# A change to a kernel

A Trainium2 kernel in raw Bass. Each change is traced through the code before it is run; then its result is given, and at the end why.

## The inputs

From the reference program:

~~~python
kernel_name = 'mk_cond_resid_d2_seqx_r2_6278c0'
_drawn_inputs = setup_inputs
def setup_inputs(seed: int=0):
    np.random.seed(seed)
    _w = jnp.asarray
    def _rec_inputs():
        import jax
        import jax.numpy as jnp
        _rk = jax.random.key(seed)
        x = -7.109e-05 + 0.9999 * jax.random.normal(jax.random.fold_in(_rk, 1), (32, 128, 2048), jnp.float32)
        _lenS = 128 - jax.random.randint(jax.random.fold_in(_rk, 7), (32,), 0, max(1, 128 // 4) + 1, jnp.int32)
        _lenS2 = 128 - jax.random.randint(jax.random.fold_in(_rk, 8), (32,), 0, max(1, 128 // 4) + 1, jnp.int32)
        itok_B_0_15 = jax.random.randint(jax.random.fold_in(_rk, 11), (32,), 0, 16, jnp.int32)
        itok_B_3_7 = jax.random.randint(jax.random.fold_in(_rk, 12), (32,), 3, 8, jnp.int32)
        return (x, itok_B_0_15, itok_B_3_7)
    x, itok_B_0_15, itok_B_3_7 = _rec_inputs()
    def _L0_cond_setup():
        import jax, jax.numpy as jnp
        import numpy as np
        B, C, T = (64, 128, 2048)
        S, D = (16, 128)
        key = jax.random.key(seed)
        k1, k2, k3 = jax.random.split(key, 3)
        x = jax.random.normal(k1, (B, C, T), dtype=jnp.float32)
        condition = jax.random.randint(k2, (B,), 0, S, dtype=jnp.int64)
        bound = float(np.sqrt(6.0 / C))
        weights = jax.random.uniform(k3, (S, C, D), dtype=jnp.float32, minval=-bound, maxval=bound)
        return {'x': x, 'condition': condition, 'weights': weights}
    _L0_cond_all = _L0_cond_setup()
    _L0_cond_in = {k: v for k, v in _L0_cond_all.items() if k in ('weights',)}
    del _L0_cond_all
    def _L1_cond_setup():
        import jax, jax.numpy as jnp
        import numpy as np
        MAX_LORAS, OUT, IN = (8, 2048, 2048)
        B, S = (4, 1024)
        key = jax.random.key(seed)
        k1, k2, k3 = jax.random.split(key, 3)
        x = jax.random.normal(k1, (B, S, IN), dtype=jnp.float32)
        weight = jax.random.normal(k2, (MAX_LORAS, OUT, IN), dtype=jnp.float32) * 0.02
        adapter_ids = jax.random.randint(k3, (B,), 0, MAX_LORAS, dtype=jnp.int32)
        return {'x': x, 'weight': weight, 'adapter_ids': adapter_ids}
    _L1_cond_all = _L1_cond_setup()
    _L1_cond_in = {k: v for k, v in _L1_cond_all.items() if k in ('weight',)}
    del _L1_cond_all
    return {'x': x, 'itok_B_0_15': itok_B_0_15, 'itok_B_3_7': itok_B_3_7, 'L0_cond_weights': _L0_cond_in['weights'], 'L1_cond_weight': _L1_cond_in['weight']}
def setup_inputs(seed=0):
    import zlib
    import numpy as np
    out = dict(_drawn_inputs(seed))
    spreads = {}
    factors = {}
    for name, (base, spread) in spreads.items():
        noise = np.random.default_rng([zlib.crc32(name.encode()), seed]).standard_normal(out[name].shape)
        drawn = base * np.exp(spread * noise) if base else spread * noise
        out[name] = jnp.asarray(drawn.astype(out[name].dtype))
    for name, factor in factors.items():
        out[name] = (out[name] * factor).astype(out[name].dtype)
    return out
~~~

## The kernel

This version passes the check below.

~~~python
from contextlib import ExitStack
import concourse.bass as bass
from concourse import mybir
F32 = mybir.dt.float32
F32R = mybir.dt.float32r
I32 = mybir.dt.int32
ALU = mybir.AluOpType
COPY = mybir.ActivationFunctionType.Copy
AX_X = mybir.AxisListType.X
ds = bass.ds
P = 128
B = 32
T = 2048
NC = 512
CHUNKS = T // NC
STEPS = CHUNKS * B
KB = T // P
SQ = 32
QUAD = P // SQ
PIECES = 4
KP = KB // PIECES
PF = SQ * KP
XF = T // QUAD
OA = NC // SQ
WBUF = KB * NC
HALF = KP * NC // 2
RAMP = 4
AHEAD = 2
UP, DOWN = (0, 1), (2, 3)
XQ = T // PIECES
EXPERTS = 8
MAXQ = 32
DMA = 16
def build(nc, x, cond, adapter, w0, w1, out):
    ctx = ExitStack()
    with ctx:
        def sb(name, shape, dt=F32):
            return ctx.enter_context(nc.sbuf_tensor(name, shape, dt))
        def ps(name, shape):
            return ctx.enter_context(nc.psum_tensor(name, shape, F32))
        def sem(name):
            return ctx.enter_context(nc.semaphore(name))
        w_high = sb("w_high", [P, 2 * WBUF], F32R)
        w_low = sb("w_low", [P, 2 * WBUF], F32R)
        w_nat = [sb(f"w_nat{s}", [P, OA * PF]) for s in range(2)]
        w_turn = [sb(f"w_turn{s}", [P, KP * NC]) for s in range(2)]
        x_nat = sb("x_nat", [P, QUAD * XF])
        x_turn = sb("x_turn", [P, KB * P])
        x_high = [sb(f"x_high{s}", [P, KB * P], F32R) for s in range(2)]
        x_low = [sb(f"x_low{s}", [P, KB * P], F32R) for s in range(2)]
        z_raw = sb("z_raw", [P, NC])
        z_high = sb("z_high", [P, NC], F32R)
        z_low = sb("z_low", [P, NC], F32R)
        a_full = [sb(f"a_full{s}", [P, P]) for s in range(2)]
        a_high = sb("a_high", [P, P], F32R)
        a_low = sb("a_low", [P, P], F32R)
        out_sb = [sb(f"out_sb{s}", [P, NC]) for s in range(2)]
        ident = sb("ident", [P, P])
        chunk_seq, counting, key_row, not_before, at_step, own, before, before_group, hot = (
            x_turn[:, i * P:(i + 1) * P] for i in range(9))
        by_group = hot[:, 0:2 * MAXQ]
        grid = x_turn[:, 9 * P:9 * P + EXPERTS * B].rearrange("p (e b) -> p e b", b=B)
        has = x_turn[:, 11 * P:11 * P + EXPERTS * B].rearrange("p (e b) -> p e b", b=B)
        small = x_turn[:, 13 * P:15 * P]
        counts, score, expert_no = (small[:, i * EXPERTS:(i + 1) * EXPERTS] for i in range(3))
        from_last, other, place, in_first, order = (small[:, 32 + i * B:32 + (i + 1) * B] for i in range(5))
        lead = small[0:1, 32 + 5 * B:32 + 5 * B + 8]
        part_i = sb("part_i", [P, 1], I32)
        seq_i = sb("seq_i", [P, 1], I32)
        quad_i = sb("quad_i", [P, 1], I32)
        ids_row = sb("ids_row", [P, B], I32)
        cond_i = sb("cond_i", [P, 1], I32)
        expert_i = sb("expert_i", [P, 1], I32)
        best_i = sb("best_i", [P, 1], I32)
        first_e = sb("first_e", [P, 1], I32)
        cols = sb("cols", [P, 16])
        COLS = ["seq", "cond", "result", "group", "first_row", "first_eye", "one",
                "quad", "key", "group_key", "rank", "start", "first", "row", "next_group", "expert"]
        def col(first, last=None):
            return cols[:, COLS.index(first):COLS.index(last or first) + 1]
        SEQ, COND, RESULT, GROUP = range(4)
        step_tab = sb("step_tab", [4, STEPS + 2], I32)
        buffer_tab = sb("buffer_tab", [4, STEPS + 2], I32)
        ROW, EYE, FIRST = range(3)
        group_tab = sb("group_tab", [3, 2 * MAXQ + 2], I32)
        first_row_tab = sb("first_row_tab", [1, 1], I32)
        first_seq_tab = sb("first_seq_tab", [1, 8], I32)
        z_ps = [ps(f"z_ps{s}", [P, NC]) for s in range(RAMP)]
        out_ps = ps("out_ps", [P, NC])
        group_ps, group_tab_ps, step_ps = z_ps[1][:, 0:1], z_ps[1][0:3, P:P + 2 * MAXQ], z_ps[0][0:4, 0:STEPS]
        ids_loaded = sem("ids_loaded")
        own_loaded = sem("own_loaded")
        consts_made = sem("consts_made")
        sort_step = sem("sort_step")
        sort_mm = sem("sort_mm")
        first_known = sem("first_known")
        tables_made = sem("tables_made")
        w_loaded = [sem(f"w_loaded{s}") for s in range(2)]
        w_diag = sem("w_diag")
        w_half_turned = sem("w_half_turned")
        w_turned = sem("w_turned")
        w_rounded = sem("w_rounded")
        w_ready = sem("w_ready")
        xq_loaded = [sem(f"xq_loaded{s}") for s in range(RAMP)]
        xq_turned = sem("xq_turned")
        xq_high_made = sem("xq_high_made")
        xq_split = sem("xq_split")
        x_loaded = sem("x_loaded")
        x_turned = sem("x_turned")
        x_high_made = sem("x_high_made")
        x_split = sem("x_split")
        a_loaded = [sem(f"a_loaded{s}") for s in range(2)]
        a_ready = sem("a_ready")
        a_high_made = sem("a_high_made")
        a_split = sem("a_split")
        gemm_done = sem("gemm_done")
        z_copied = sem("z_copied")
        z_split = sem("z_split")
        out_made = sem("out_made")
        out_copied = sem("out_copied")
        out_stored = [sem(f"out_stored{s}") for s in range(2)]
        ramp_high = [x_high[0][:], x_high[1][:]] + [w_high[:, WBUF + s * T:WBUF + (s + 1) * T] for s in (2, 3)]
        ramp_low = [x_low[0][:], x_low[1][:]] + [w_low[:, WBUF + s * T:WBUF + (s + 1) * T] for s in (2, 3)]
        block = ctx.enter_context(nc.Block())
        def by_step(eng, row, t, most, tab=step_tab):
            return eng.value_load(tab[row:row + 1, ds(t, 1)], min_val=0, max_val=most)
        def of_group(eng, row, q, most, least=0):
            return eng.value_load(group_tab[row:row + 1, ds(q, 1)], min_val=least, max_val=most)
        def count_groups(eng):
            return by_step(eng, GROUP, STEPS - 1, MAXQ - 1) + 1
        def load_sequence(eng, b):
            for j in range(QUAD):
                eng.dma_start(x_nat[j * SQ:(j + 1) * SQ, :].rearrange("p (a f) -> p a f", a=QUAD),
                              x[ds(b, 1), :, j * XF:(j + 1) * XF].rearrange("o (a p) f -> p (o a) f", p=SQ))\
                    .then_inc(x_loaded, DMA)
        rows = w1.rearrange("e o i -> (e o) i")
        def first_row(eng):
            return eng.value_load(first_row_tab[:], min_val=0, max_val=rows.shape[0] - NC)
        def first_seq(eng, s):
            return eng.value_load(first_seq_tab[:, s:s + 1], min_val=0, max_val=B - 1)
        def load_piece(eng, m, row, quads):
            chunk = rows[ds(row, NC), :].rearrange("(a p) i -> p a i", p=SQ)
            for j in quads:
                i0 = j * XF + m * PF
                eng.dma_start(w_nat[m % 2][j * SQ:(j + 1) * SQ, :].rearrange("p (a f) -> p a f", f=PF),
                              chunk[:, :, i0:i0 + PF]).then_inc(w_loaded[m % 2], DMA)
        def load_x_quarter(eng, m, s, b, quads):
            for j in quads:
                i0 = j * XF + m * PF
                eng.dma_start(x_nat[j * SQ:(j + 1) * SQ, s * XQ:(s + 1) * XQ].rearrange("p (a f) -> p a f", a=QUAD),
                              x[ds(b, 1), :, i0:i0 + PF].rearrange("o (a p) f -> p (o a) f", p=SQ))\
                    .then_inc(xq_loaded[s], DMA)
        @block.sync
        def _(sp):
            sp.dma_start(ids_row[:], adapter.partition_broadcast(P)).then_inc(ids_loaded, DMA)
            sp.dma_start(cond_i[:], bass.AP(cond.tensor, 0, [[0, CHUNKS], [1, B], [1, 1]])).then_inc(own_loaded, DMA)
            sp.dma_start(expert_i[:], bass.AP(adapter.tensor, 0, [[0, CHUNKS], [1, B], [1, 1]])).then_inc(own_loaded, DMA)
            sp.wait_ge(first_known, 1)
            row0 = first_row(sp)
            load_piece(sp, 0, row0, UP)
            sp.wait_ge(first_known, 2)
            seqs = {}
            for s in (0, 2):
                seqs[s] = first_seq(sp, s)
                load_x_quarter(sp, 0, s, seqs[s], UP + DOWN)
            for m in range(1, PIECES):
                sp.wait_ge(w_turned, m + 1)
                load_piece(sp, m, row0, UP + DOWN)
                for s in (0, 2):
                    sp.wait_ge(xq_turned, (m - 1) * RAMP + s + 1)
                    load_x_quarter(sp, m, s, seqs[s], UP + DOWN)
            sp.wait_ge(tables_made, 2)
            row1 = of_group(sp, ROW, 1, rows.shape[0] - NC)
            for i in range(AHEAD):
                b = by_step(sp, SEQ, RAMP + i, B - 1)
                for m in range(PIECES):
                    if i == 0:
                        sp.wait_ge(xq_turned, (PIECES - 1) * RAMP + m + 1)
                    else:
                        sp.wait_ge(x_turned, 2 * (RAMP + i - 1) + m // 2 + 1)
                    load_x_quarter(sp, m, m, b, UP + DOWN)
                sp.wait_ge(w_turned, PIECES + i + 1)
                load_piece(sp, i, row1, UP + DOWN)
            for m in range(AHEAD, PIECES):
                sp.wait_ge(w_turned, PIECES + m + 1)
                load_piece(sp, m, row1, UP + DOWN)
            with sp.Fori(2, count_groups(sp)) as q:
                row = of_group(sp, ROW, q, rows.shape[0] - NC)
                for m in range(PIECES):
                    sp.wait_ge(w_turned, q * PIECES + m + 1)
                    load_piece(sp, m, row, UP + DOWN)
        @block.gpsimd
        def _(pool):
            pool.sem_inc(x_split, 2 * RAMP)
            nc.gpsimd.iota(grid, [[1, EXPERTS], [0, B]], channel_multiplier=0,
                           allow_small_or_imprecise_dtypes=True).then_inc(consts_made, 1)
            nc.gpsimd.iota(expert_no, [[1, EXPERTS]], channel_multiplier=0,
                           allow_small_or_imprecise_dtypes=True).then_inc(consts_made, 1)
            nc.gpsimd.iota(from_last, [[-1, B]], base=B, channel_multiplier=0,
                           allow_small_or_imprecise_dtypes=True).then_inc(consts_made, 1)
            nc.gpsimd.memset(ident[:], 0.0).then_inc(consts_made, 1)
            nc.gpsimd.iota(chunk_seq.rearrange("p (c b) -> p c b", b=B), [[512, CHUNKS], [1, B]], channel_multiplier=0,
                           allow_small_or_imprecise_dtypes=True).then_inc(consts_made, 1)
            nc.gpsimd.iota(counting, [[1, P]], channel_multiplier=0,
                           allow_small_or_imprecise_dtypes=True).then_inc(consts_made, 1)
            nc.gpsimd.iota(part_i[:], [[0, 1]], channel_multiplier=1).then_inc(consts_made, 1)
            pool.wait_ge(consts_made, 4)
            nc.gpsimd.affine_select(out=ident[:], in_=ident[:], compare_op=ALU.not_equal, fill=1.0, base=0,
                                    pattern=[[-1, P]], channel_multiplier=1).then_inc(consts_made, 1)
            pool.wait_ge(consts_made, CONSTS)
            def x_rest(t, s, halves=(0, 1)):
                for h in halves:
                    half = slice(h * T // 2, (h + 1) * T // 2)
                    pool.wait_ge(x_high_made, t * 2 + (h + 1))
                    nc.gpsimd.tensor_tensor(x_low[s][:, half], x_turn[:, half], x_high[s][:, half], ALU.subtract)\
                        .then_inc(x_split, 1)
            def z_rest(t):
                pool.wait_ge(z_copied, 2 * t + 2)
                nc.gpsimd.tensor_tensor(z_low[:], z_raw[:], z_high[:], ALU.subtract).then_inc(z_split, 1)
            def add_eye(s, loads):
                pool.wait_ge(a_loaded[s], loads * DMA)
                nc.gpsimd.tensor_tensor(a_full[s][:], a_full[s][:], ident[:], ALU.add).then_inc(a_ready, 1)
            def a_rest(t, s):
                pool.wait_ge(a_high_made, t + 1)
                nc.gpsimd.tensor_tensor(a_low[:], a_full[s][:], a_high[:], ALU.subtract).then_inc(a_split, 1)
            for m in range(PIECES):
                for s in range(RAMP):
                    part = slice(m * XQ, (m + 1) * XQ)
                    pool.wait_ge(xq_high_made, m * RAMP + s + 1)
                    nc.gpsimd.tensor_tensor(ramp_low[s][:, part], x_turn[:, s * XQ:(s + 1) * XQ], ramp_high[s][:, part],
                                            ALU.subtract).then_inc(xq_split, 1)
                if m == 0:
                    add_eye(0, 1)
                if m == 1:
                    a_rest(0, 0)
                    add_eye(1, 1)
            z_rest(0)
            x_rest(4, 0, (0,))
            a_rest(1, 1)
            z_rest(1)
            x_rest(4, 0, (1,))
            add_eye(0, 2)
            a_rest(2, 0)
            z_rest(2)
            add_eye(1, 2)
            a_rest(3, 1)
            z_rest(3)
            x_rest(5, 1)
            add_eye(0, 3)
            a_rest(4, 0)
            with pool.Fori(RAMP // 2, STEPS // 2 - 1) as p:
                for s in (1, 0):
                    t = 2 * p + (2 - s)
                    z_rest(t - 1)
                    x_rest(t + 1, 1 - s)
                    add_eye(s, p + (2 - s))
                    a_rest(t, s)
            z_rest(STEPS - 2)
            add_eye(1, STEPS // 2)
            a_rest(STEPS - 1, 1)
        @block.scalar
        def _(act):
            act.sem_inc(out_copied, 1)
            act.sem_inc(x_loaded, (RAMP + AHEAD) * QUAD * DMA)
            act.sem_inc(x_high_made, 2 * RAMP)
            def load_x(t):
                load_sequence(act, by_step(act, SEQ, t, B - 1))
            def load_a(t, s):
                c = by_step(act, COND, t, w0.shape[0] - 1)
                act.dma_start(a_full[s][:], w0[ds(c, 1), :, :].rearrange("o c d -> (o c) d"))\
                    .then_inc(a_loaded[s], DMA)
            def take_x(t, s):
                for h in range(2):
                    half = slice(h * T // 2, (h + 1) * T // 2)
                    act.wait_ge(x_turned, t * 2 + (h + 1))
                    nc.scalar.activation(x_high[s][:, half], x_turn[:, half], COPY).then_inc(x_high_made, 1)
            def take_z(t, s, raw=True):
                act.wait_ge(gemm_done, t + 2)
                if raw:
                    nc.scalar.activation(z_raw[:], z_ps[s][:], COPY).then_inc(z_copied, 1)
                nc.scalar.activation(z_high[:], z_ps[s][:], COPY).then_inc(z_copied, 1)
            def take_out(t, s, stored):
                at = by_step(act, RESULT, t, B * P * T - NC)
                if stored is not None:
                    act.wait_ge(out_stored[s], stored * DMA)
                act.wait_ge(out_made, t + 1)
                nc.scalar.activation(out_sb[s][:], out_ps[:], COPY).then_inc(out_copied, 1)
                act.wait_ge(out_copied, t + 2)
                act.dma_start(bass.AP(out.tensor, at, [[T, P], [1, NC]]), out_sb[s][:]).then_inc(out_stored[s], DMA)
            def take_a(t, s):
                act.wait_ge(a_ready, t + 1)
                nc.scalar.activation(a_high[:], a_full[s][:], COPY).then_inc(a_high_made, 1)
            def beside(t, s, stored, more=True):
                take_z(t - 1, 1 - s)
                if more:
                    take_x(t + 1, 1 - s)
                    load_x(t + 2)
                    act.wait_ge(a_split, t)
                    load_a(t + 1, 1 - s)
                take_out(t - 1, 1 - s, stored)
                take_a(t, s)
            act.wait_ge(consts_made, CONSTS)
            nc.scalar.activation(out_sb[0][:, 0:1], ident[:, 0:1], COPY)
            act.wait_ge(first_known, 1)
            load_piece(act, 0, first_row(act), DOWN)
            act.wait_ge(first_known, 2)
            seqs = {}
            for s in (1, 3):
                seqs[s] = first_seq(act, s)
                load_x_quarter(act, 0, s, seqs[s], DOWN + UP)
            def round_w(m, h):
                if h == 0:
                    act.wait_ge(w_half_turned, m + 1)
                else:
                    act.wait_ge(w_turned, m + 3)
                at = m * KP * NC + h * HALF
                nc.scalar.activation(w_high[:, at:at + HALF], w_turn[m % 2][:, h * HALF:(h + 1) * HALF], COPY)\
                    .then_inc(w_rounded, 1)
            def round_x_quarter(m, s):
                act.wait_ge(xq_turned, m * RAMP + s + 1)
                nc.scalar.activation(ramp_high[s][:, m * XQ:(m + 1) * XQ], x_turn[:, s * XQ:(s + 1) * XQ], COPY)\
                    .then_inc(xq_high_made, 1)
            for m in range(PIECES):
                round_w(m, 0)
                round_x_quarter(m, 0)
                round_w(m, 1)
                for s in range(1, RAMP):
                    round_x_quarter(m, s)
                    if s in seqs and m < PIECES - 1:
                        load_x_quarter(act, m + 1, s, seqs[s], DOWN + UP)
                if m == 0:
                    act.wait_ge(tables_made, 2)
                    load_a(0, 0)
                    load_a(1, 1)
                if m == 1:
                    take_a(0, 0)
                if m == 2:
                    act.wait_ge(a_split, 1)
                    load_a(2, 0)
            take_z(0, 0)
            take_x(4, 0)
            take_out(0, 0, None)
            take_a(1, 1)
            act.wait_ge(out_made, 1)
            take_z(1, 1)
            act.wait_ge(a_split, 2)
            load_a(3, 1)
            take_out(1, 1, None)
            take_a(2, 0)
            act.wait_ge(out_made, 2)
            take_z(2, 2)
            take_x(5, 1)
            load_x(6)
            act.wait_ge(a_split, 3)
            load_a(4, 0)
            take_out(2, 0, 1)
            take_a(3, 1)
            act.wait_ge(out_made, 3)
            take_z(3, 3)
            act.wait_ge(a_split, 4)
            load_a(5, 1)
            take_out(3, 1, 1)
            take_a(4, 0)
            with act.Fori(RAMP // 2, STEPS // 2 - 1) as p:
                beside(2 * p + 1, 1, p)
                beside(2 * p + 2, 0, p)
            beside(STEPS - 1, 1, STEPS // 2 - 1, more=False)
            take_z(STEPS - 1, 1, raw=False)
            take_out(STEPS - 1, 1, STEPS // 2 - 1)
            for s in range(2):
                act.wait_ge(out_stored[s], STEPS // 2 * DMA)
        @block.vector
        def _(dve):
            done = [0]
            def link(instruction):
                done[0] += 1
                instruction.then_inc(sort_step, 1)
                dve.wait_ge(sort_step, done[0])
            dve.sem_inc(w_turned, 2)
            dve.sem_inc(x_turned, 2 * RAMP)
            nc.vector.memset(cols[:], 0.0).then_inc(sort_step, 1)
            nc.vector.memset(step_tab[:], 0).then_inc(sort_step, 1)
            done[0] = 2
            dve.wait_ge(consts_made, CONSTS)
            nc.vector.tensor_scalar(seq_i[:], part_i[:], B - 1, None, ALU.bitwise_and).then_inc(sort_step, 1)
            nc.vector.tensor_scalar(quad_i[:], part_i[:], P - B, None, ALU.bitwise_and).then_inc(sort_step, 1)
            done[0] += 2
            dve.wait_ge(sort_step, done[0])
            nc.vector.tensor_copy(col("seq"), seq_i[:]).then_inc(sort_step, 1)
            nc.vector.tensor_copy(col("quad"), quad_i[:]).then_inc(sort_step, 1)
            nc.vector.tensor_scalar(col("result"), quad_i[:], float(NC // B), None, ALU.mult).then_inc(sort_step, 1)
            nc.vector.memset(col("one"), 1.0).then_inc(sort_step, 1)
            done[0] += 4
            dve.wait_ge(sort_step, done[0])
            link(nc.vector.scalar_tensor_tensor(out=col("result"), in0=col("seq"), scalar=float(P * T),
                                                in1=col("result"), op0=ALU.mult, op1=ALU.add))
            dve.wait_ge(ids_loaded, DMA)
            link(nc.vector.tensor_tensor(has, ids_row[:].unsqueeze(1).to_broadcast([P, EXPERTS, B]), grid, ALU.is_equal))
            link(nc.vector.tensor_reduce(counts, has, AX_X, ALU.add))
            link(nc.vector.scalar_tensor_tensor(out=score, in0=counts, scalar=float(EXPERTS), in1=expert_no,
                                                op0=ALU.mult, op1=ALU.add))
            link(nc.vector.tensor_reduce(best_i[:], score, AX_X, ALU.max))
            link(nc.vector.tensor_scalar(first_e[:], best_i[:], EXPERTS - 1, None, ALU.bitwise_and))
            nc.vector.tensor_scalar(first_row_tab[:], first_e[0:1, :], T.bit_length() - 1, None, ALU.logical_shift_left)\
                .then_inc(first_known, 1)
            link(nc.vector.tensor_tensor(in_first, ids_row[:], first_e[:].to_broadcast([P, B]), ALU.is_equal))
            link(nc.vector.tensor_tensor(order, in_first, from_last, ALU.mult))
            link(nc.vector.max(lead, order[0:1, :]))
            nc.vector.tensor_scalar(first_seq_tab[:], lead, -1.0, float(B), ALU.mult, ALU.add).then_inc(first_known, 1)
            link(nc.vector.tensor_tensor(other, ids_row[:], first_e[:].to_broadcast([P, B]), ALU.not_equal))
            link(nc.vector.scalar_tensor_tensor(out=place, in0=ids_row[:], scalar=1.0, in1=other,
                                                op0=ALU.add, op1=ALU.mult))
            link(nc.vector.scalar_tensor_tensor(
                out=key_row.rearrange("p (c b) -> p c b", b=B),
                in0=place.unsqueeze(1).to_broadcast([P, CHUNKS, B]), scalar=float(B),
                in1=chunk_seq.rearrange("p (c b) -> p c b", b=B), op0=ALU.mult, op1=ALU.add))
            link(nc.vector.tensor_tensor(own, key_row, ident[:], ALU.mult))
            link(nc.vector.reduce_sum(col("key"), own, AX_X))
            nc.vector.tensor_scalar(before, key_row, col("key"), None, ALU.is_lt).then_inc(sort_step, 1)
            nc.vector.tensor_tensor(col("group_key"), col("key"), col("seq"), ALU.subtract).then_inc(sort_step, 1)
            nc.vector.tensor_scalar(not_before, key_row, col("key"), None, ALU.is_ge).then_inc(sort_step, 1)
            done[0] += 3
            dve.wait_ge(sort_step, done[0])
            nc.vector.tensor_scalar(before_group, key_row, col("group_key"), None, ALU.is_lt).then_inc(sort_step, 1)
            nc.vector.reduce_sum(col("rank"), before, AX_X).then_inc(sort_step, 1)
            done[0] += 2
            dve.wait_ge(sort_step, done[0])
            link(nc.vector.reduce_sum(col("start"), before_group, AX_X))
            link(nc.vector.tensor_tensor(col("first"), col("rank"), col("start"), ALU.is_equal))
            assert done[0] == RANKED
            nc.vector.tensor_scalar(at_step, counting, col("rank"), None, ALU.is_equal).then_inc(sort_step, 1)
            dve.wait_ge(own_loaded, 2 * DMA)
            nc.vector.tensor_copy(col("cond"), cond_i[:]).then_inc(sort_step, 1)
            nc.vector.tensor_copy(col("expert"), expert_i[:]).then_inc(sort_step, 1)
            nc.vector.tensor_scalar(col("row"), col("quad"), float(NC // B), None, ALU.mult).then_inc(sort_step, 1)
            nc.vector.tensor_tensor(col("first_eye"), col("quad"), col("first"), ALU.mult).then_inc(sort_step, 1)
            done[0] += 5
            dve.wait_ge(sort_step, done[0])
            link(nc.vector.scalar_tensor_tensor(out=col("row"), in0=col("expert"), scalar=float(T),
                                                in1=col("row"), op0=ALU.mult, op1=ALU.add))
            nc.vector.tensor_tensor(col("first_row"), col("row"), col("first"), ALU.mult).then_inc(sort_step, 1)
            dve.wait_ge(sort_mm, 1)
            nc.vector.tensor_scalar(col("group"), group_ps, -1.0, None, ALU.add).then_inc(sort_step, 1)
            nc.vector.tensor_copy(col("next_group"), group_ps).then_inc(sort_step, 1)
            done[0] += 3
            dve.wait_ge(sort_step, done[0])
            nc.vector.tensor_scalar(by_group[:, 0:MAXQ], counting[:, 0:MAXQ], col("group"), None,
                                    ALU.is_equal).then_inc(sort_step, 1)
            nc.vector.tensor_scalar(by_group[:, MAXQ:], counting[:, 0:MAXQ], col("next_group"), None,
                                    ALU.is_ge).then_inc(sort_step, 1)
            done[0] += 2
            assert done[0] == GROUPED
            dve.wait_ge(sort_mm, 2)
            nc.vector.tensor_copy(group_tab[:, 0:2 * MAXQ], group_tab_ps).then_inc(tables_made, 1)
            dve.wait_ge(sort_mm, 3)
            link(nc.vector.tensor_copy(step_tab[:, 0:STEPS], step_ps))
            nc.vector.tensor_scalar(buffer_tab[:], step_tab[:], 1, WBUF.bit_length() - 1, ALU.bitwise_and,
                                    ALU.logical_shift_left).then_inc(tables_made, 1)
            def add_identity(n, m, eye):
                squares = bass.AP(w_nat[m % 2], m * KP * PF, [[OA * PF, P], [PF + SQ, KP], [1, SQ]])
                one = ident[:, ds(eye, SQ)].unsqueeze(1).to_broadcast([P, KP, SQ])
                nc.vector.tensor_tensor(squares, squares, one, ALU.add).then_inc(w_diag, 1)
                dve.wait_ge(w_diag, n + 1)
            def turn(m, r0, r1):
                nat = w_nat[m % 2][:].rearrange("p (a r c) -> p r a c", r=KP, c=SQ)
                turned = w_turn[m % 2][:].rearrange("p (r a c) -> p r a c", r=KP, c=SQ)
                return nc.vector.transpose(turned[:, r0:r1], nat[:, r0:r1])
            def turn_x_by_quarters(i):
                for m in range(PIECES):
                    dve.wait_ge(xq_loaded[m], (PIECES + i + 1) * (QUAD * DMA))
                    if i == 0:
                        dve.wait_ge(xq_split, (PIECES - 1) * RAMP + m + 1)
                    else:
                        dve.wait_ge(x_split, 2 * (RAMP + i - 1) + m // 2 + 1)
                    part = slice(m * XQ, (m + 1) * XQ)
                    turned = nc.vector.transpose(x_turn[:, part].rearrange("p (k a c) -> p k a c", a=QUAD, c=SQ),
                                                 x_nat[:, part].rearrange("p (a k c) -> p k a c", a=QUAD, c=SQ))
                    if m % 2 == 1:
                        turned.then_inc(x_turned, 1)
            def turn_x(t, ahead):
                dve.wait_ge(x_loaded, t * (QUAD * DMA) + (ahead + 1) * (QUAD * DMA))
                for h in range(2):
                    blocks = slice(h * KB // 2, (h + 1) * KB // 2)
                    dve.wait_ge(x_split, t * 2 + (2 * ahead - 1 + h))
                    nc.vector.transpose(x_turn[:].rearrange("p (k a c) -> p k a c", a=QUAD, c=SQ)[:, blocks],
                                        x_nat[:].rearrange("p (a k c) -> p k a c", a=QUAD, c=SQ)[:, blocks])\
                        .then_inc(x_turned, 1)
            def turn_x_quarter(m, s):
                dve.wait_ge(xq_loaded[s], (m + 1) * (QUAD * DMA))
                if m > 0:
                    dve.wait_ge(xq_split, (m - 1) * RAMP + s + 1)
                part = slice(s * XQ, (s + 1) * XQ)
                nc.vector.transpose(x_turn[:, part].rearrange("p (k a c) -> p k a c", a=QUAD, c=SQ),
                                    x_nat[:, part].rearrange("p (a k c) -> p k a c", a=QUAD, c=SQ)).then_inc(xq_turned, 1)
            def low_half(m, h):
                at = m * KP * NC + h * HALF
                dve.wait_ge(w_rounded, 2 * m + h + 1)
                return nc.vector.tensor_tensor(w_low[:, at:at + HALF], w_turn[m % 2][:, h * HALF:(h + 1) * HALF],
                                               w_high[:, at:at + HALF], ALU.subtract)
            for m in range(PIECES):
                dve.wait_ge(w_loaded[m % 2], (m // 2 + 1) * (QUAD * DMA))
                add_identity(m, m, 0)
                if m >= 2:
                    dve.wait_ge(w_ready, m - 1)
                turn(m, 0, KP // 2).then_inc(w_half_turned, 1)
                turn_x_quarter(m, 0)
                turn(m, KP // 2, KP).then_inc(w_turned, 1)
                low_half(m, 0)
                turn_x_quarter(m, 1)
                low_half(m, 1).then_inc(w_ready, 1)
                turn_x_quarter(m, 2)
                turn_x_quarter(m, 3)
            def prepare(q, buf, eye, m):
                n = q * PIECES + m
                at = buf * WBUF + m * KP * NC
                high = w_high[:, at:at + KP * NC]
                low = w_low[:, at:at + KP * NC]
                dve.wait_ge(w_loaded[m % 2], (q * 2 + m // 2 + 1) * (QUAD * DMA))
                add_identity(n, m, eye)
                dve.wait_ge(w_ready, n - 1)
                turn(m, 0, KP).then_inc(w_turned, 1)
                dve.wait_ge(w_turned, n + 3)
                nc.vector.tensor_copy(high, w_turn[m % 2][:]).then_inc(w_rounded, 1)
                dve.wait_ge(w_rounded, n + PIECES + 1)
                nc.vector.tensor_tensor(low, w_turn[m % 2][:], high, ALU.subtract).then_inc(w_ready, 1)
            def turn_ahead(start, end):
                with dve.If(end > start):
                    with dve.Fori(start, end) as t:
                        turn_x(t, 2)
            def beside_first():
                eye = of_group(dve, EYE, 1, P - SQ)
                end = of_group(dve, FIRST, MAXQ + 1, STEPS - 1, RAMP)
                turn_x_by_quarters(0)
                prepare(1, 1, eye, 0)
                turn_x_by_quarters(1)
                prepare(1, 1, eye, 1)
                with dve.If(end > 4):
                    turn_x(4, 2)
                dve.wait_ge(gemm_done, 4)
                prepare(1, 1, eye, 2)
                with dve.If(end > 5):
                    turn_x(5, 2)
                dve.wait_ge(gemm_done, 5)
                prepare(1, 1, eye, 3)
                turn_ahead(6, end)
            def beside(q, buf):
                eye = of_group(dve, EYE, q + 1, P - SQ)
                start = of_group(dve, FIRST, q + MAXQ, STEPS - 1, RAMP)
                end = of_group(dve, FIRST, q + (MAXQ + 1), STEPS - 1, RAMP)
                dve.wait_ge(gemm_done, start + 1)
                for m in range(PIECES):
                    prepare(q + 1, buf, eye, m)
                    if m == 0:
                        turn_x(start, 2)
                    elif m < PIECES - 1:
                        with dve.If(end > start + m):
                            turn_x(start, m + 2)
                    else:
                        turn_ahead(start + m, end)
            beside_first()
            with dve.Fori(1, count_groups(dve) - 1, 2) as q:
                beside(q, 0)
                beside(q + 1, 1)
            last_start = of_group(dve, FIRST, count_groups(dve) + (MAXQ - 1), STEPS - 1, RAMP)
            turn_ahead(last_start, STEPS - 1)
            dve.wait_ge(z_copied, 2 * STEPS - 1)
            nc.vector.tensor_tensor(z_low[:], z_ps[1][:], z_high[:], ALU.subtract).then_inc(z_split, 1)
        @block.tensor
        def _(pe):
            pe.sem_inc(gemm_done, 1)
            pe.wait_ge(sort_step, RANKED)
            nc.tensor.matmul(group_ps, not_before, col("first"), start=True, stop=True).then_inc(sort_mm, 1)
            pe.wait_ge(sort_step, GROUPED)
            nc.tensor.matmul(group_tab_ps, col("first_row", "one"), by_group, start=True, stop=True).then_inc(sort_mm, 1)
            nc.tensor.matmul(step_ps, col("seq", "group"), at_step, start=True, stop=True).then_inc(sort_mm, 1)
            pe.wait_ge(tables_made, 2)
            def of_step(t):
                return by_step(pe, GROUP, t, MAXQ - 1), by_step(pe, GROUP, t, WBUF, buffer_tab)
            def high_passes(t, s, q, at, first=0, end=KB):
                for k in range(first, end):
                    if k % (KB // 2) == 0:
                        pe.wait_ge(x_high_made, t * 2 + (1 + 2 * k // KB))
                    if k % KP == 0:
                        pe.wait_ge(w_ready, q * PIECES + (k // KP + 1))
                    xs = x_high[s][:, k * P:(k + 1) * P]
                    nc.tensor.matmul(z_ps[s][:], xs, w_high[:, ds(at + k * NC, NC)], start=(k == 0), stop=False)
                    nc.tensor.matmul(z_ps[s][:], xs, w_low[:, ds(at + k * NC, NC)], start=False, stop=False)
            def low_pass(t, s, at):
                for k in range(KB):
                    if k % (KB // 2) == 0:
                        pe.wait_ge(x_split, t * 2 + (1 + 2 * k // KB))
                    xs = x_low[s][:, k * P:(k + 1) * P]
                    last = nc.tensor.matmul(z_ps[s][:], xs, w_high[:, ds(at + k * NC, NC)],
                                            start=False, stop=(k == KB - 1))
                last.then_inc(gemm_done, 1)
            def by_a(t, copies):
                pe.wait_ge(z_copied, copies)
                pe.wait_ge(a_split, t + 1)
                pe.wait_ge(out_copied, t + 1)
                nc.tensor.matmul(out_ps[:], a_high[:], z_high[:], start=True, stop=False)
                nc.tensor.matmul(out_ps[:], a_low[:], z_high[:], start=False, stop=False)
                pe.wait_ge(z_split, t + 1)
                nc.tensor.matmul(out_ps[:], a_high[:], z_low[:], start=False, stop=True).then_inc(out_made, 1)
            def step(t, s):
                q, at = of_step(t)
                high_passes(t, s, q, at)
                by_a(t - 1, t * 2)
                low_pass(t, s, at)
            def ramp_piece(m, s):
                ks = range(m * KP, (m + 1) * KP)
                pe.wait_ge(xq_high_made, m * RAMP + s + 1)
                for k in ks:
                    if k % (KP // 2) == 0:
                        pe.wait_ge(w_rounded, 2 * k // KP + 1)
                    nc.tensor.matmul(z_ps[s][:], ramp_high[s][:, k * P:(k + 1) * P], w_high[:, k * NC:(k + 1) * NC],
                                     start=(k == 0), stop=False)
                pe.wait_ge(xq_split, m * RAMP + s + 1)
                for k in ks:
                    nc.tensor.matmul(z_ps[s][:], ramp_low[s][:, k * P:(k + 1) * P], w_high[:, k * NC:(k + 1) * NC],
                                     start=False, stop=False)
                pe.wait_ge(w_ready, m + 1)
                for k in ks:
                    last = nc.tensor.matmul(z_ps[s][:], ramp_high[s][:, k * P:(k + 1) * P], w_low[:, k * NC:(k + 1) * NC],
                                            start=False, stop=(k == KB - 1))
                return last
            for m in range(PIECES - 1):
                for s in range(RAMP):
                    ramp_piece(m, s)
            for s in range(RAMP):
                if s == RAMP - 1:
                    by_a(0, 2)
                ramp_piece(PIECES - 1, s).then_inc(gemm_done, 1)
            q, at = of_step(RAMP)
            high_passes(RAMP, 0, q, at, 0, KP)
            by_a(1, 4)
            high_passes(RAMP, 0, q, at, KP, 3 * KP)
            by_a(2, 6)
            high_passes(RAMP, 0, q, at, 3 * KP)
            low_pass(RAMP, 0, at)
            by_a(3, 8)
            with nc.Fori(RAMP // 2, STEPS // 2 - 1, engines=(mybir.EngineType.PE,), hint_back_edge=True) as p:
                step(2 * p + 1, 1)
                step(2 * p + 2, 0)
            step(STEPS - 1, 1)
            by_a(STEPS - 1, 2 * STEPS - 1)
CONSTS = 8
RANKED = 29
GROUPED = 40
_INS = ["x", "itok_B_0_15", "itok_B_3_7", "L0_cond_weights", "L1_cond_weight"]
def kernel(**inputs):
    import numpy as np
    import concourse.bacc as bacc
    from concourse.bass_utils import run_bass_kernel_spmd
    nc = bacc.Bacc("TRN2", target_bir_lowering=False, num_devices=1, dynamic_dma_scratch_size=1024)
    arrays, args = {}, []
    for name in _INS:
        a = np.ascontiguousarray(inputs[name])
        arrays[f"in_{name}"] = a
        args.append(nc.dram_tensor(f"in_{name}", a.shape, mybir.dt.from_np(a.dtype), kind="ExternalInput").ap())
    args.append(nc.dram_tensor("out", (B, P, T), F32, kind="ExternalOutput").ap())
    build(nc, *args)
    r = run_bass_kernel_spmd(nc, [arrays], core_ids=[0])
    return r.results[0]["out"]
~~~

## The check

Each version is built for the chip and then run in the instruction-level simulator with its race detector on. The run must end, and the outputs must be finite and agree with the reference within bounds. A version can fail by a data race, a semaphore race, a deadlock, NaN or inf, wrong values, a read of memory that it has not written, or a refusal by the build. The simulator fills memory that was never written with NaN and refuses most reads of bytes that still belong to an earlier tile. The race detector takes semaphore waits and drains, with what follows from them, as order. Queue order serves between TensorE's matmuls and transposes, except in the row-tile case below; on another engine it does not order a compute instruction's write after an earlier compute instruction's read, whatever the distance. It also counts as data races, when nothing orders them, two engines on one PSUM bank and 32-partition quadrant, reads included; two matmuls from different row tiles of one tiling mode into one bank and quadrant; and two Pool instructions in which different Q7 cores both read or both write the same 16 partitions, the cores being counted from each operand's start partition. A wait on an engine's compute instruction covers its earlier compute instructions. Most reads of SBUF or PSUM bytes last written under another tensor's name are refused, padding included.

## Change 1, to the kernel above

~~~diff
--- before.py
+++ after.py
@@ -119,9 +119,18 @@
         out_made = sem("out_made")
         out_copied = sem("out_copied")
         out_stored = [sem(f"out_stored{s}") for s in range(2)]
+        end_copied = [sem(f"end_copied{h}") for h in range(2)]
+        end_stored = [sem(f"end_stored{h}") for h in range(2)]
         ramp_high = [x_high[0][:], x_high[1][:]] + [w_high[:, WBUF + s * T:WBUF + (s + 1) * T] for s in (2, 3)]
         ramp_low = [x_low[0][:], x_low[1][:]] + [w_low[:, WBUF + s * T:WBUF + (s + 1) * T] for s in (2, 3)]
+        END = [slice(h * NC // 2, (h + 1) * NC // 2) for h in range(2)]
+        end_ps = [z_ps[2], z_ps[3]]
         block = ctx.enter_context(nc.Block())
+        def store_end(eng, h, at):
+            eng.wait_ge(end_copied[h], 1)
+            eng.dma_start(bass.AP(out.tensor, at, [[T, P], [1, NC // 2]]), out_sb[1][:, END[h]])\
+                .then_inc(end_stored[h], DMA)
+            eng.wait_ge(end_stored[h], DMA)
         def by_step(eng, row, t, most, tab=step_tab):
             return eng.value_load(tab[row:row + 1, ds(t, 1)], min_val=0, max_val=most)
         def of_group(eng, row, q, most, least=0):
@@ -189,6 +198,7 @@
                 for m in range(PIECES):
                     sp.wait_ge(w_turned, q * PIECES + m + 1)
                     load_piece(sp, m, row, UP + DOWN)
+            store_end(sp, 1, by_step(sp, RESULT, STEPS - 1, B * P * T - NC) + NC // 2)
         @block.gpsimd
         def _(pool):
             pool.sem_inc(x_split, 2 * RAMP)
@@ -365,10 +375,15 @@
                 beside(2 * p + 1, 1, p)
                 beside(2 * p + 2, 0, p)
             beside(STEPS - 1, 1, STEPS // 2 - 1, more=False)
-            take_z(STEPS - 1, 1, raw=False)
-            take_out(STEPS - 1, 1, STEPS // 2 - 1)
-            for s in range(2):
-                act.wait_ge(out_stored[s], STEPS // 2 * DMA)
+            act.wait_ge(gemm_done, STEPS + 1)
+            for h in range(2):
+                nc.scalar.activation(z_high[:, END[h]], z_ps[1][:, END[h]], COPY).then_inc(z_copied, 1)
+            at = by_step(act, RESULT, STEPS - 1, B * P * T - NC)
+            act.wait_ge(out_stored[1], (STEPS // 2 - 1) * DMA)
+            act.wait_ge(out_made, STEPS)
+            nc.scalar.activation(out_sb[1][:, END[0]], end_ps[0][:, END[0]], COPY).then_inc(end_copied[0], 1)
+            store_end(act, 0, at)
+            act.wait_ge(out_stored[0], STEPS // 2 * DMA)
         @block.vector
         def _(dve):
             done = [0]
@@ -563,8 +578,13 @@
                 beside(q + 1, 1)
             last_start = of_group(dve, FIRST, count_groups(dve) + (MAXQ - 1), STEPS - 1, RAMP)
             turn_ahead(last_start, STEPS - 1)
-            dve.wait_ge(z_copied, 2 * STEPS - 1)
-            nc.vector.tensor_tensor(z_low[:], z_ps[1][:], z_high[:], ALU.subtract).then_inc(z_split, 1)
+            for h in range(2):
+                dve.wait_ge(z_copied, 2 * STEPS - 1 + h)
+                nc.vector.tensor_tensor(z_low[:, END[h]], z_ps[1][:, END[h]], z_high[:, END[h]], ALU.subtract)\
+                    .then_inc(z_split, 1)
+            dve.wait_ge(out_stored[1], (STEPS // 2 - 1) * DMA)
+            dve.wait_ge(out_made, STEPS + 1)
+            nc.vector.tensor_copy(out_sb[1][:, END[1]], end_ps[1][:, END[1]]).then_inc(end_copied[1], 1)
         @block.tensor
         def _(pe):
             pe.sem_inc(gemm_done, 1)
@@ -642,7 +662,15 @@
                 step(2 * p + 1, 1)
                 step(2 * p + 2, 0)
             step(STEPS - 1, 1)
-            by_a(STEPS - 1, 2 * STEPS - 1)
+            pe.wait_ge(a_split, STEPS)
+            for h in range(2):
+                pe.wait_ge(z_copied, 2 * STEPS - 1 + h)
+                nc.tensor.matmul(end_ps[h][:, END[h]], a_high[:], z_high[:, END[h]], start=True, stop=False)
+                nc.tensor.matmul(end_ps[h][:, END[h]], a_low[:], z_high[:, END[h]], start=False, stop=False)
+            for h in range(2):
+                pe.wait_ge(z_split, STEPS + h)
+                nc.tensor.matmul(end_ps[h][:, END[h]], a_high[:], z_low[:, END[h]], start=False, stop=True)\
+                    .then_inc(out_made, 1)
 CONSTS = 8
 RANKED = 29
 GROUPED = 40
~~~

### Trace

1. The hunks, in order.
 - Declarations: semaphores `end_copied[0..1]` and `end_stored[0..1]`, slices `END` = columns 0:256 and 256:512, `end_ps = [z_ps[2], z_ps[3]]`, and a helper `store_end` that stores a half of `out_sb[1]`.
 - SP: after its loop, `store_end(sp, 1, ...)` with offset RESULT + 256.
 - ACT: the last `take_z`/`take_out` become two half copies of `z_ps[1]` into `z_high` (each increments `z_copied`), one half copy of `z_ps[2]` into `out_sb[1]`, a store, and a wait on `out_stored[0]`.
 - DVE: the last subtraction is split into two halves reading `z_ps[1]`, followed by a copy of `end_ps[1]` half 1 into `out_sb[1]`.
 - PE: the last `by_a` is replaced by six half matmuls into `z_ps[2]` and `z_ps[3]`, with two `out_made` increments.

2. Counts first. STEPS = 4*32 = 128. ACT calls `take_z` for t = 0..126 (0 to 3 in the ramp, the rest as `take_z(t - 1, 1 - s)` in `beside`, the last being `beside(127, ...)`). Each adds 2, so `z_copied` is 254 before the tail. The new half copies bring it to 255 and 256. DVE and PE wait for 255 and 256, that is `2 * STEPS - 1 + h`. These agree.

3. `gemm_done` starts at 1 and gains one per step, so `gemm_done >= 129` means that step 127's low pass is complete. `z_split`: Pool's `z_rest` runs for t = 0..126, giving 127. DVE adds 128 and 129. PE waits for `STEPS + h` = 128 and 129. `out_made`: `by_a(0..126)` gives 127; the new last matmuls give 128 and 129. ACT waits for 128 and DVE for 129. No count is short.

4. `out_stored[1]`: odd steps 1..125 are stored by `take_out`, 63 stores, so `(STEPS // 2 - 1) * DMA` = 63*16 is reachable by ACT and DVE. `out_stored[0]` receives 64 stores for the even steps 0..126, the last in `beside(127, ...)`, and the wait is for 64*16. Removing the old last wait on `out_stored[1]` leaves its final store to `end_stored`, which is waited for by SP and ACT.

5. Can the tail deadlock? ACT copies two halves, then waits for `out_made` 128. PE needs `z_copied` 255 and 256, both issued by ACT before that wait, then `z_split` 128 from DVE, which needs only 255. DVE's halves precede its `out_made` 129 wait. SP waits for `end_copied[1]`, after all its loads. There is no cycle.

6. Is the reuse of `z_ps[2]` and `z_ps[3]` safe? They were last read by `take_z(2, 2)` and `take_z(3, 3)`, whose `z_copied` increments PE waited for in `by_a(2, 6)` and `by_a(3, 8)`, well before the tail. Each has its own bank: [P, 512] fp32 is 2 KiB per partition. The half 0 group has `start=True` in one bank and half 1's in another, so the interleaved groups do not clear each other's written bits. The PSUM page of the Trainium skill says the clear covers the bank of the output only.

7. Do `z_high` and `z_low` get overwritten early? ACT writes `z_high` after `gemm_done` 129. PE put `by_a(126, ...)` before step 127's `low_pass`, and that `by_a` waited for `z_split` 127, so Pool's read and PE's earlier reads are covered. While ACT writes columns 256:512, PE and DVE read only columns 0:256. Those bytes are disjoint.

8. Now the PSUM side of the same overlap. ACT issues, for h = 0 and then h = 1:
 `nc.scalar.activation(z_high[:, END[h]], z_ps[1][:, END[h]], COPY).then_inc(z_copied, 1)`.
 DVE, for h = 0, passes `dve.wait_ge(z_copied, 2 * STEPS - 1 + h)` at 255, which is the completion of ACT's h = 0 copy only. It then runs `tensor_tensor(z_low[:, END[0]], z_ps[1][:, END[0]], z_high[:, END[0]], ALU.subtract)`.
 Is anything ordering this DVE read against ACT's h = 1 read of `z_ps[1][:, 256:512]`? ACT has no wait between its two copies, and DVE waits for 256 only before its second subtraction. So the two run with no order between them.

9. Do they share a bank? `z_ps[1]` is 512 fp32 per partition, exactly one 2 KiB bank, and both accesses span all 128 partitions, hence all four quadrants. Disjoint columns do not help: the Trainium skill's PSUM page states that ScalarE reading together with VectorE reading one bank and quadrant collides, also at disjoint columns. The check counts reads as well. Before the change, DVE waited for 255 when that count came from the single full-width ACT copy, so the bank had just one reader at a time. The split loses that.
 Finding: a PSUM bank conflict between ACT's h = 1 copy and DVE's h = 0 subtraction.

10. The remaining places. PE's first matmuls into `z_ps[2]` do not touch `z_ps[1]`. ACT reads `z_ps[2]` after `out_made` 128, while PE's last matmul writes `z_ps[3]`; DVE reads `z_ps[3]` after 129. Banks differ or waits separate them. `out_sb[1]` halves are written after `out_stored[1]` reaches 63*16 and are stored after their own `end_copied`. The SP offset is RESULT + 256 within the same row pieces, and `step_tab` was covered by SP's wait for `tables_made` 2.

11. Operand legality: DVE's subtraction has one PSUM input and one SBUF input, the output `z_low` is in SBUF, and the half matmuls have 256 columns inside a bank. The PE reads of `a_high` and `a_low` are covered by `a_split` 128, with ACT's write behind it through `a_high_made`. Nothing here would be refused.

12. Weighing: the counts, the values and the store path hold, and no wait is left unsatisfied. One fault stands, the unordered ACT and DVE reads of the bank of `z_ps[1]`. The missing order does not depend on timing, since no wait ties DVE's first subtraction to ACT's second copy. The forecast is a data race reported as a PSUM bank conflict.

Verdict before the run: it fails with a data race (chance of passing: 4 in 100).

### Result

The version failed with a data race.

~~~text
PsumBankConflict: PSUM bank conflict (core 0): DVE READ(z_ps1) and the earlier Activation READ(z_ps1) both use PSUM bank 1, partitions 0-31, and nothing orders them: the earlier instruction is Activation instruction #1565 and engine DVE is only synchronized with Activation instructions through #1564.
Prior Instruction I-1587 : ACT Activation out=[dt.float32r@z_high_set+256:[[512, 128], [1, 256]]] in=[dt.float32@z_ps1_set+256:[[512, 128], [1, 256]], 0, 1, 0] func=ActivationFunctionType.Copy  update:S[z_copied]++1
Current Instruction I-2346 : DVE TensorTensor wait:S[z_copied]>=255 out=[dt.float32r@z_low_set:[[512, 128], [1, 256]]] in=[dt.float32@z_ps1_set:[[512, 128], [1, 256]], dt.float32r@z_high_set:[[512, 128], [1, 256]]] op=AluOpType.subtract  update:S[z_split]++1
~~~

## Trying a fix

Steps 8 and 9 found this: I-2346 is DVE's first subtraction, released at `z_copied` 255; I-1587 (Activation #1565) is ACT's second copy, which makes 256. Both read `z_ps1`, bank 1. A repair has DVE wait for 256 first; ACT and PE keep their halves.

~~~diff
--- before.py
+++ after.py
@@ -579,6 +579,6 @@
             last_start = of_group(dve, FIRST, count_groups(dve) + (MAXQ - 1), STEPS - 1, RAMP)
             turn_ahead(last_start, STEPS - 1)
+            dve.wait_ge(z_copied, 2 * STEPS)
             for h in range(2):
-                dve.wait_ge(z_copied, 2 * STEPS - 1 + h)
                 nc.vector.tensor_tensor(z_low[:, END[h]], z_ps[1][:, END[h]], z_high[:, END[h]], ALU.subtract)\
                     .then_inc(z_split, 1)
~~~

At `z_copied` 256 both ACT copies are complete, so DVE alone reads the bank of `z_ps[1]`. ACT issues both copies before it waits for `out_made`, so 256 is always reached. PE still starts half 0 at 255, in the banks of `z_ps[2]` and `z_ps[3]`. The remaining risk is a fault in the new store path that the first message hid; the counts of steps 2 to 5 speak against it. Chance of passing: 92 in 100.

The patched version passed the check.

The run confirms that waiting for 256 removes the conflict and that the rest of the tail passes; the patched version was not run on a chip. The patch cures the fault. It gives up the overlap of DVE's first subtraction with ACT's second copy. ACT could instead wait for `z_split` 128 before that copy, which gives up the same overlap; that variant was not run. The forecast's "in the banks of `z_ps[2]` and `z_ps[3]`" is loose: half 0 goes to `z_ps[2]` alone.

## Why change 1 failed

The rule is in the check and the Trainium skill's PSUM page: two engines on one bank and 32-partition quadrant conflict, reads included, even at disjoint columns.

In the passing kernel one full-width copy made the count that DVE waited for, so that wait covered ACT's whole read.

Where the two reads overlap in time on a chip, the result would be harmed: the same page measured ScalarE and VectorE reads of one bank and quadrant raising `PSUM_COLLISION` with mostly wrong data. This kernel was not run on a chip.

The trace in hindsight. Steps 8 and 9 decided it: the missing order between the two engines, then the shared bank at disjoint columns. The recounts hold: 127 calls of `take_z` give 254, `gemm_done` ends at 129, Pool gives `z_split` 127, and `out_stored[1]` collects 63 stores before the tail. The failing run settles the conflict and says nothing of the rest of the tail. The patched version keeps that rest as the change wrote it and passed, which bears out steps 5 and 10 as far as the check reaches.

To carry over. When one PSUM evacuation is split into column halves so that a second engine can start on the first half, check whether both halves lie in one bank and quadrant. Disjoint columns do not separate ScalarE and VectorE reads there, so the halves need different banks or a wait that orders the two engines' reads, in either order.
